# A change to a kernel

A Trainium2 kernel in raw Bass. Each change is traced through the code before it is run; then its result is given, and at the end why.

## The inputs

From the reference program:

~~~python
kernel_name = 'mk_prb_d2_jaxref_r8_1b3f9f'
~~~

The reference program's inputs, by name, type and shape:

~~~text
L0_attn_seq: float32 [4, 256, 256]
L0_attn_w_norm: float32 [256]
L0_attn_w_qkv: float32 [256, 6144]
L0_attn_w_out: float32 [2048, 256]
L0_attn_pm: float32 [2, 32, 16, 64]
L0_ffn_weight: float32 [256, 256]
L0_ffn_bias: float32 [256]
L0_ffn_ln_gamma: float32 [256]
L0_ffn_ln_beta: float32 [256]
L1_attn_w_qkv: float32 [2560, 256]
L1_attn_w_o: float32 [256, 2048]
L1_ffn_w_fc: float32 [1024, 256]
L1_ffn_w_proj: float32 [256, 1024]
~~~

## The kernel

This version passes the check below. Parts that the changes do not touch are left out, as marked.

~~~python
from contextlib import ExitStack
import numpy as np
import concourse.bass as bass
from concourse import mybir
F32 = mybir.dt.float32
F32R = mybir.dt.float32r
BF16 = mybir.dt.bfloat16
ALU = mybir.AluOpType
ACT = mybir.ActivationFunctionType
AX = mybir.AxisListType
P = 128
B, SEQ, DIM = 4, 256, 256
KC = DIM // P
H, DH = 32, 64
HKV = 4
HG = H // HKV
HC = H * DH // P
QKV1 = (H + 2 * HKV) * DH
FF = 4 * DIM
THETA = 10000.0
EPS_LN, EPS_BIT = 1e-5, 1e-6
EPS_RMS = float(np.finfo(np.float32).eps)
MAGIC = 1.5 * 2.0 ** 23
MASKED = -1e30
WQ0_PIECES = 4
RING = 6
ITS = B * HKV
UNITS = 6
C_ID, C_MASK, C_EVEN, C_ONE, C_QC, C_QS, C_KC, C_KS = (P * i for i in range(8))
C_ALL = 8 * P
# ... lines 31 to 41 left out
        sin = np.sin(ang).astype(np.float32)
# ... lines 43 to 49 left out
ORDER = ([("wq0T", j) for j in range(HC // 2)] + [("yT0", b) for b in range(B)]
# ... lines 51 to 54 left out
RING_QKV = 5
assert len(ORDER) % RING == 0
UNIT = {key: n for n, key in enumerate(ORDER)}
RELEASES = {"yT0": "act", "ffn0T": "act", "wq0T": "act", "score0": "dve", "qkvT": "dve", "probT0": "act",
            "out0": "dve", "fcT": "act", "projT": "act", "yT1": "dve"}
HI = {u: sum(w in ("qkvT", "yT1") for w, _ in ORDER[:n + 1]) for u, n in UNIT.items()}
def released(engine, n):
    return sum(RELEASES[what] == engine for what, _ in ORDER[:n + 1])
def build(nc, seq, w_qkv0, w_out0, pm, w_ffn0, bias0, w_qkv1, w_o1, w_fc, w_proj, vec, const, out):
    with ExitStack() as ctx:
        def sb(name, shape, dt=F32):
            return ctx.enter_context(nc.sbuf_tensor(name, shape, dt))
        def sem(name):
            return ctx.enter_context(nc.semaphore(name))
        bank = [ctx.enter_context(nc.psum_tensor(f"bank{i}", [P, 512], F32)) for i in range(8)]
# ... lines 70 to 91 left out
        def at(name, offset, shape, dt=F32):
            ends[0] = max(ends[0], offset + 4 * int(np.prod(shape[1:])))
            return nc.alloc_sbuf_tensor_at(name, shape, dt, offset=base + offset)
        K = 1024
# ... lines 96 to 109 left out
        kT = [at(f"kT{i}", 104 * K + 2 * K * i, [P, 2, SEQ], F32R) for i in range(2)]
        k_nat = at("k_nat", 108 * K, [P, 2, 2, 2, DH])
        rope_k = at("rope_k", 110 * K, [P, 2, 2, DH])
# ... lines 113 to 156 left out
        f_fac, f_fc, f_gelu, f_norm, f_y, f_T, f_hi, f_lo, f_out, f_add = (
            sem("f_" + n) for n in ("fac", "fc", "gelu", "norm", "y", "T", "hi", "lo", "out", "add"))
        sh_full, sh_hi, sh_done = sem("sh_full"), sem("sh_hi"), sem("sh_done")
        full = {6: sem("full6"), 7: sem("full7")}
        free = {6: sem("free6"), 7: sem("free7")}
        qn_done, kn_done = sem("qn_done"), sem("kn_done")
        s_full, s_max, s_exp, t_full, t_hi, t_lo, pv_done = (sem(n) for n in
                                                             ("s_full", "s_max", "s_exp", "t_full", "t_hi", "t_lo", "pv_done"))
        v_hi, rs_done, s_norm, o_hi, o_done = sem("v_hi"), sem("rs_done"), sem("s_norm"), sem("o_hi"), sem("o_done")
        stored = sem("stored")
        block = ctx.enter_context(nc.Block())
        FILLS = {7: ["q0", "kv", "qT0", "qT2", "wo0"], 6: ["q1", "qT1", "qT3", "kT", "wo1"]}
        BEFORE, FIRST, INNER, LAST, AFTER = range(5)
        def fills(it):
            return it * 5 + 3
        def place(what, it, kind):
            b = 7 if what in FILLS[7] else 6
            there = [w for w in FILLS[b] if (w[0:2] == "wo" and kind in (INNER, LAST, AFTER))
                     or (w[0] in "qk" and kind in (BEFORE, FIRST, INNER))]
            before = {BEFORE: 0, FIRST: 4, LAST: fills(ITS - 1), AFTER: fills(ITS - 1) + 1}
            return b, (before[kind] if kind in before else fills(it)) + there.index(what)
        def iterations(engine, iteration):
            iteration(0, 0, FIRST)
            with engine.Fori(0, (ITS - B) // B) as i:
                for n in range(1, B + 1):
                    iteration(i * B + n, n % B, INNER)
            for n in (ITS - 3, ITS - 2, ITS - 1):
                iteration(n, n % B, LAST if n == ITS - 1 else INNER)
        def unit_heads(u):
            return (4, 4 * u, P) if u < 2 else (2, 2 * (u - 2), 2 * P)
        def head_places(u, par):
            heads, h, _ = unit_heads(u)
            c = 1 if u >= 2 else 0
            for odd in range(2):
                rows = slice(DH * odd, DH * odd + DH)
                yield (bank[4 + u % 2][rows, 0:P * heads].rearrange("p (j s q) -> p j s q", s=2, q=P)[:, :, odd, :],
                       *(oT[par][w][rows, h // 2:(h + heads) // 2, P * c:P * c + P] for w in range(2)))
        TILES = 8
        STEPS = TILES + 4
        SHADE = [("qkvT", j) for j in range(RING_QKV, QKV1 // 256)] + [("woT", j) for j in range(HC // 2)]
        SHADE_QKV = QKV1 // 256 - RING_QKV
        SHADE_STEPS = {0: (0, 1), 1: (2, 3), 2: (4, 5), 3: (6, 7), 4: (8, 9), 5: (10, 11), 6: (12,)}
        PROJECT_STEPS = {7: ("q0", "q1"), 8: ("kv",)}
        TURN_STEPS = {9: ("qT0", "qT1"), 10: ("qT2", "qT3"), 11: ("kT",)}
        def shade_places(n):
            what, j = SHADE[n]
            src = bank[6 + n % 2][:, :].rearrange("p (k n) -> p k n", k=2)
            if what == "qkvT":
                return [w[:, :, 256 * j:256 * j + 256] for w in qkvT], src
            return [w[:, 2 * j:2 * j + 2, :] for w in woT], src
        @block.sync
        def _(sp):
# ... lines 209 to 227 left out
            for b, w in ((7, "wo0"), (6, "wo1")):
                sp.wait_ge(free[b], place(w, ITS, AFTER)[1] + 1)
            sp.dma_start(out.rearrange("b (p e) d -> p b e d", e=2), x[:, :, :, :]).then_inc(stored, 16)
            sp.wait_ge(stored, 16)
        @block.scalar
        def _(act):
            act.dma_start(vecs[:, :, :], vec).then_inc(ld["vec"], 16)
            act.dma_start(m0[2 * H:2 * H + 1, :], bias0.rearrange("(a n) -> a n", a=1)).then_inc(ld["bias"], 16)
            def unit(what, j=0):
                n = UNIT[(what, j)]
                act.wait_ge(filled, n + 1)
                return bank[n % RING]
# ... lines 240 to 268 left out
            def fc_T(j):
                ps = unit("fcT", j)
                nc.scalar.activation(fcT[:, :, 256 * j:256 * j + 256], ps[:, :].rearrange("p (k n) -> p k n", k=KC),
                                     ACT.Identity, bias=neg_magic[:, 0:1]).then_inc(rel["act"], 1)
# ... lines 273 to 276 left out
            def qkv_hi(j):
                ps = unit("qkvT", j)
                nc.scalar.activation(qkvT[0][:, :, 256 * j:256 * j + 256], ps[:, :].rearrange("p (k n) -> p k n", k=KC),
                                     ACT.Copy).then_inc(hi_done, 1)
            def y1_hi(b):
                ps = unit("yT1", b)[:, :].rearrange("p (k e t) -> p k t e", k=KC, e=2)
                for k in range(KC):
                    ins = nc.scalar.activation(xT[0][:, k, SEQ * b:SEQ * b + SEQ].rearrange("p (t e) -> p t e", e=2),
                                               ps[:, k, :, :], ACT.Copy)
                ins.then_inc(hi_done, 1)
            for what, j in ORDER[UNIT[("fcT", 2)]:UNIT[("yT1", 2)]]:
# ... lines 288 to 298 left out
                elif what == "yT1":
                    y1_hi(j)
            def copy_q(c, it, kind):
                b, n = place(f"q{c}", it, kind)
                act.wait_ge(full[b], n + 1)
                if kind != BEFORE:
                    act.wait_ge(qn_done, it * 2 + c + 1)
                nc.scalar.activation(q_raw[:, c, :], bank[b][:, :], ACT.Copy).then_inc(free[b], 1)
            def hi_lo_T(what, it, kind, par):
                b, n = place(what, it, kind)
                act.wait_ge(full[b], n + 1)
                if what == "kT":
                    dst = kT[par][:, :, :]
                    src = bank[b][:, :].rearrange("p (s t) -> p s t", s=2)
                else:
                    j = int(what[2])
                    c, h = j // 2, 4 * (j % 2)
                    dst = qT[par][:, h:h + 4, P * c:P * c + P]
                    src = bank[b][:, :].rearrange("p (h t) -> p h t", h=4)
                nc.scalar.activation(dst, src, ACT.Copy).then_inc(free[b], 1)
            def gelu(t):
                act.wait_ge(f_fc, t + 1)
                for half in range(2):
                    ins = nc.scalar.activation(ffn_h[t][:, 512 * half:512 * half + 512],
                                               bank[2 * (t % 2) + half][:, :], ACT.Gelu, scale=ffac[:, t, 0:1])
                ins.then_inc(f_gelu, 1)
            def hidden_hi(t, half):
                if 0 <= t < TILES:
                    act.wait_ge(f_T, 2 * t + half + 1)
                    nc.scalar.activation(hT[t % 2][0][:, 4 * half:4 * half + 4, :],
                                         bank[4][:, :].rearrange("p (k n) -> p k n", k=4),
                                         ACT.Copy).then_inc(f_hi, 1)
            def hidden_y(t):
                act.wait_ge(f_norm, t + 1)
                nc.scalar.activation(ffn_h[t][:, :], ffn_h[t][:, :], ACT.Identity, bias=ffac[:, t, 4:5],
                                     scale=ffac[:, t, 3:4]).then_inc(f_y, 1)
            act.wait_ge(f_fac, 1)
            for step in range(STEPS):
# ... lines 337 to 345 left out
                for n in SHADE_STEPS.get(step, ()):
                    act.wait_ge(sh_full, n + 1)
                    (hi, _), src = shade_places(n)
                    nc.scalar.activation(hi, src, ACT.Copy).then_inc(sh_hi, 1)
                if step == min(PROJECT_STEPS):
                    copy_q(0, -1, BEFORE)
# ... lines 352 to 354 left out
            def probs(it, u, par, kind):
                n = it * UNITS + u
                if u >= 3 or kind != FIRST:
                    act.wait_ge(t_full, n - 2)
                act.wait_ge(s_max, n + 1)
                heads, h, wide = unit_heads(u)
                h += 8 * (u >= 2)
                for j in range(heads):
                    ins = nc.scalar.activation(prob[u % 3][:, wide * j:wide * j + wide], bank[u % 2][:, wide * j:wide * j + wide],
                                               ACT.Exp, bias=neg_max[par][:, h + j:h + j + 1],
                                               accum_out=sums[par][:, h + j:h + j + 1])
                ins.then_inc(s_exp, 1)
            def probs_T(it, u, early=False):
                n = it * UNITS + u
                act.wait_ge(t_full, n + 1)
                if not early:
                    act.wait_ge(pv_done, n - 1)
                nc.scalar.activation(probT[u % 2][0][:, :], bank[2 + u % 2][:, :], ACT.Copy).then_inc(t_hi, 1)
            def heads_hi(it, u, par, first=False):
                act.wait_ge(pv_done, it * UNITS + u + 1)
                if u == 0 and not first:
                    for b in (6, 7):
                        act.wait_ge(full[b], fills(it))
                for src, hi, _ in head_places(u, par):
                    ins = nc.scalar.activation(hi, src, ACT.Copy)
                ins.then_inc(o_hi, 1)
            def iteration(it, b_it, kind):
                par = b_it % 2
                for u in range(UNITS):
                    if u >= 2:
                        probs_T(it, u - 2, early=kind == FIRST and u < 4)
                    elif kind != FIRST:
                        probs_T(it - 1, u + 4)
                    probs(it, u, par, kind)
                    if u in (0, 1) and kind != LAST:
                        copy_q(u, it, kind)
                    if u >= 3:
                        heads_hi(it, u - 3, par, first=kind == FIRST)
                    elif kind != FIRST:
                        heads_hi(it - 1, u + 3, 1 - par)
                    if kind != LAST:
                        for what in {3: ("qT0", "qT1"), 4: ("qT2", "qT3"), 5: ("kT",)}.get(u, ()):
                            hi_lo_T(what, it, kind, 1 - par)
            iterations(act, iteration)
            for u in (4, 5):
# ... lines 400 to 403 left out
        def _(pool):
            pool.memset(blk_k[:, :], 0.0).then_inc(zeroed, 1)
            pool.memset(blk_v[:, :], 0.0).then_inc(zeroed, 1)
            pool.wait_ge(zeroed, 2)
            pool.memset(probT0[2 * H:2 * H + 1, :], 1.0).then_inc(zeroed, 1)
            pool.wait_ge(zeroed, 3)
            pool.memset(neg_half[:, :, :], -0.5).then_inc(zeroed, 1)
            pool.wait_ge(zeroed, 4)
            def root(a, n):
                pool.wait_ge(root_in, n)
                pool.tensor_tensor(a, a, neg_half[:, 0:a.shape[1], 0:a.shape[2]], ALU.pow).then_inc(root_out, 1)
            def own(ins, n):
                ins.then_inc(s_pool, 1)
                pool.wait_ge(s_pool, n)
            root(tok[:, 0:1, :], 1)
            root(tok[:, 4:5, :], 2)
            for b in range(B):
                root(tok[:, 0:2, 2 * b:2 * b + 2], b + 3)
            OWN = 5
            def queries(it, kind, n):
                for c in range(2):
                    b, m = place(f"q{c}", it, kind)
                    pool.wait_ge(free[b], m + 1)
                    if c == 0 and kind != BEFORE:
                        if kind == FIRST:
                            pool.wait_ge(full[6], place("kT", -1, BEFORE)[1] + 1)
                            pool.wait_ge(full[7], place("qT2", -1, BEFORE)[1] + 1)
                        else:
                            pool.wait_ge(full[6], fills(it))
                            pool.wait_ge(full[7], fills(it))
                    hi, lo = (q_nat[:, c, :, s, :] for s in range(2))
                    q, a, z = (t[:, c, :].rearrange("p (h d) -> p h d", h=HG) for t in (q_raw, rope_a, rope_b))
                    cos = cst[:, C_QC + DH * c:C_QC + DH * c + DH].rearrange("p (a n) -> p a n", a=1).to_broadcast([P, HG, DH])
                    sin = cst[:, C_QS + DH * c:C_QS + DH * c + DH].rearrange("p (a n) -> p a n", a=1)
                    half = DH // 2
                    pool.tensor_tensor(a, q, cos, ALU.mult)
                    for s in range(2):
                        dst, src = slice(half * s, half * s + half), slice(half * (1 - s), half * (1 - s) + half)
                        ins = pool.tensor_tensor(z[:, :, dst], q[:, :, src], sin[:, :, dst].to_broadcast([P, HG, half]), ALU.mult)
                    own(ins, n + 2 * c + 1)
                    pool.tensor_tensor(hi.bitcast(F32R), a, z, ALU.add)
                    own(pool.tensor_tensor(a, a, z, ALU.add), n + 2 * c + 2)
                    pool.tensor_tensor(lo, a, hi, ALU.subtract).then_inc(qn_done, 1)
            def keys(it, kind, n):
                b, m = place("kv", it, kind)
                pool.wait_ge(free[b], m + 1)
                k1, k2 = rope_k[:, 0, :, :], rope_k[:, 1, :, :]
                for w in range(2):
                    pool.tensor_tensor(k_nat[:, 0, :, w, :].bitcast(F32R), k1, k2, ALU.add)
                own(pool.tensor_tensor(k1, k1, k2, ALU.add), n + 5)
                for w in range(2):
                    ins = pool.tensor_tensor(k_nat[:, 1, :, w, :], k1, k_nat[:, 0, :, w, :], ALU.subtract)
                ins.then_inc(kn_done, 1)
            def prepare(it, kind, n):
                queries(it, kind, n)
                keys(it, kind, n)
            for step in range(TILES + 1):
                if step >= 1:
                    root(ffac[:, step - 1:step, 1:2], step + B + 2)
            pool.wait_ge(ld["rope"], 16)
            prepare(-1, BEFORE, 0)
            prepare(0, FIRST, OWN)
# ... lines 466 to 469 left out
        def _(dve):
            count = [0]
            def link(ins):
                count[0] += 1
                ins.then_inc(s_dve, 1)
                dve.wait_ge(s_dve, count[0])
            def ask(dst, src, eps):
                dve.tensor_scalar(dst, src, eps, None, ALU.add).then_inc(root_in, 1)
            def unit(what, j=0):
                n = UNIT[(what, j)]
                dve.wait_ge(filled, n + 1)
                return bank[n % RING]
            def layer_stats(tiles):
                for t in tiles:
                    ins = dve.bn_stats(stats[:, t, :], x[:, t // 2, t % 2, :])
                link(ins)
                for t in tiles:
                    ins = dve.bn_aggr(mv[:, t, :], stats[:, t, :])
                link(ins)
# ... lines 489 to 497 left out
            layer_stats(range(8))
            dve.tensor_scalar(rc, var, 1.0 + EPS_LN, EPS_LN * EPS_LN, ALU.mult, ALU.add).then_inc(root_in, 1)
            link(dve.tensor_scalar(ms, var, EPS_LN, None, ALU.add))
            link(dve.reciprocal(ms, ms))
# ... lines 502 to 504 left out
            link(dve.tensor_scalar(ms, ms, EPS_RMS, None, ALU.add))
            dve.tensor_tensor(f1, ms, c, ALU.mult).then_inc(root_in, 1)
            for n, (name, w) in enumerate((("ffn0", nat_ffn0), ("fc", nat_fc))):
                dve.wait_ge(ld[name], 16)
# ... lines 509 to 515 left out
            def ternary(w, inverse):
                link(dve.tensor_scalar(w, w, inverse, 1.0, ALU.mult, ALU.min))
                return dve.tensor_scalar(w, w, -1.0, MAGIC, ALU.max, ALU.add)
            dve.wait_ge(g_mm, HC // 2)
            dve.tensor_copy(gT[:, :], bank[6][0:2 * H, 0:DIM]).then_inc(gT_done, 1)
            dve.wait_ge(ld["proj"], 16)
            dve.tensor_reduce(wsum[:, 2:3], nat_proj[:, :, :], AX.XY, ALU.add, apply_absolute_value=True).then_inc(sum_in, 1)
            dve.wait_ge(sum_out, 1)
            dve.tensor_scalar(winv[:, 0:1], bank[7][:, 0:1], 1.0 / (DIM * DIM), 1e-5, ALU.mult, ALU.add)
# ... lines 525 to 560 left out
            def qkv_lo(j):
                ps = unit("qkvT", j)
                at = slice(256 * j, 256 * j + 256)
                dve.wait_ge(hi_done, HI[("qkvT", j)])
                dve.tensor_tensor(qkvT[1][:, :, at], ps[:, :].rearrange("p (k n) -> p k n", k=KC),
                                  qkvT[0][:, :, at].bitcast(F32), ALU.subtract).then_inc(rel["dve"], 1)
            def y1_lo(b):
                ps = unit("yT1", b)[:, :].rearrange("p (k e t) -> p k t e", k=KC, e=2)
                dve.wait_ge(hi_done, HI[("yT1", b)])
                for k in range(KC):
                    at = slice(SEQ * b, SEQ * b + SEQ)
                    ins = dve.tensor_tensor(xT[1][:, k, at].rearrange("p (t e) -> p t e", e=2), ps[:, k, :, :],
                                            xT[0][:, k, at].bitcast(F32).rearrange("p (t e) -> p t e", e=2), ALU.subtract)
                ins.then_inc(rel["dve"], 1)
            def norm1(b):
                dve.wait_ge(root_out, b + 3)
                for t in (2 * b, 2 * b + 1):
                    ins = dve.tensor_scalar(y1[:, b, t % 2, :], x[:, b, t % 2, :], mean[:, t:t + 1], r[:, t:t + 1],
                                            ALU.subtract, ALU.mult)
                ins.then_inc(y1_done, 1)
            for what, b in ORDER[UNIT[("out0", 0)]:UNIT[("yT1", 2)]]:
# ... lines 582 to 585 left out
                else:
                    ps = unit("out0", b)
                    dve.tensor_tensor(x[:, b, :, :], x[:, b, :, :], ps[:, :].rearrange("p (e n) -> p e n", e=2),
                                      ALU.add).then_inc(rel["dve"], 1)
                    dve.wait_ge(rel["dve"], released("dve", UNIT[("out0", b)]))
                    layer_stats((2 * b, 2 * b + 1))
# ... lines 592 to 602 left out
            link(dve.tensor_tensor(c, c, f1, ALU.mult))
            dve.tensor_scalar(ffac[:, :, 0], c, wscale[:, 1:2], None, ALU.mult).then_inc(f_fac, 1)
            def hidden_stats(t):
                dve.wait_ge(f_gelu, t + 1)
                dve.bn_stats(fstat[:, t, 0:6], ffn_h[t][:, 0:512])
                link(dve.bn_stats(fstat[:, t, 6:12], ffn_h[t][:, 512:1024]))
                link(dve.bn_aggr(fmv[:, t, :], fstat[:, t, :]))
                fm, fv = fmv[:, t, 0:1], fmv[:, t, 1:2]
                ask(ffac[:, t, 1:2], fv, EPS_BIT)
                link(dve.reciprocal(ffac[:, t, 2:3], fv))
                link(dve.tensor_tensor(ffac[:, t, 2:3], ffac[:, t, 2:3], fv, ALU.mult))
            def hidden_factors(t):
                dve.wait_ge(root_out, t + B + 3)
                link(dve.tensor_scalar(ffac[:, t, 3:4], ffac[:, t, 1:2], ffac[:, t, 2:3], wscale[:, 2:3], ALU.mult, ALU.mult))
                dve.tensor_scalar(ffac[:, t, 4:5], ffac[:, t, 3:4], fmv[:, t, 0:1], -1.0, ALU.mult, ALU.mult).then_inc(f_norm, 1)
            def hidden_lo(t, half):
                dve.wait_ge(f_hi, 2 * t + half + 1)
                dve.tensor_tensor(hT[t % 2][1][:, 4 * half:4 * half + 4, :], bank[4][:, :].rearrange("p (k n) -> p k n", k=4),
                                  hT[t % 2][0][:, 4 * half:4 * half + 4, :].bitcast(F32), ALU.subtract).then_inc(f_lo, 1)
            def ffn_add(t):
                dve.wait_ge(f_out, t + 1)
                dve.tensor_tensor(x[:, t // 2, t % 2, :], x[:, t // 2, t % 2, :], bank[5][:, 0:DIM],
                                  ALU.add).then_inc(f_add, 1)
            def rope_kv(it, kind, par):
                b, n = place("kv", it, kind)
                dve.wait_ge(full[b], n + 1)
                if kind != BEFORE:
                    dve.wait_ge(kn_done, it + 1)
                kv = bank[b][:, 0:2 * P].rearrange("p (c w d) -> p c w d", c=2, w=2)
                cos = cst[:, C_KC:C_KC + P].rearrange("p (c d) -> p c d", c=2)
                sin = cst[:, C_KS:C_KS + P].rearrange("p (c s d) -> p c s d", c=2, s=2)
                twice = [P, 2, 2, DH]
                val = kv[:, :, 1, :].rearrange("p c (a d) -> p c a d", a=1).to_broadcast(twice)
                hi, lo = (v[par][:, :, s, :].rearrange("p c (t d) -> p c t d", t=2) for s in range(2))
                dve.tensor_copy(hi, val).then_inc(v_hi, 1)
                dve.tensor_tensor(rope_k[:, 0, :, :], kv[:, :, 0, :], cos, ALU.mult)
                for s in range(2):
                    d = DH // 2
                    dve.tensor_tensor(rope_k[:, 1, :, d * s:d * s + d], kv[:, :, 0, d * (1 - s):d * (1 - s) + d],
                                      sin[:, :, s, :], ALU.mult)
                dve.wait_ge(v_hi, it + 2)
                dve.tensor_tensor(lo, val, hi.bitcast(F32), ALU.subtract).then_inc(free[b], 1)
            for step in range(STEPS):
                t = step - 3
# ... lines 647 to 659 left out
                for n in SHADE_STEPS.get(step, ()):
                    dve.wait_ge(sh_hi, n + 1)
                    (hi, lo), src = shade_places(n)
                    dve.tensor_tensor(lo, src, hi.bitcast(F32), ALU.subtract).then_inc(sh_done, 1)
                if "kv" in PROJECT_STEPS.get(step, ()):
                    dve.wait_ge(ld["rope"], 16)
                    rope_kv(-1, BEFORE, 0)
            def maxima(it, u, par):
                dve.wait_ge(s_full, it * UNITS + u + 1)
                heads, h, _ = unit_heads(u)
                h += 8 * (u >= 2)
                dve.tensor_reduce(neg_max[par][:, h:h + heads], bank[u % 2][:, :].rearrange("p (h k) -> p h k", h=heads),
                                  AX.X, ALU.max, negate=True).then_inc(s_max, 1)
            def probs_lo(it, u):
                dve.wait_ge(t_hi, it * UNITS + u + 1)
                hi, lo = probT[u % 2]
                dve.tensor_tensor(lo[:, :], bank[2 + u % 2][:, :], hi[:, :].bitcast(F32), ALU.subtract).then_inc(t_lo, 1)
            def normalise(it, u, par):
                n = it * UNITS + u
                dve.wait_ge(s_exp, n + 1)
                heads, h, wide = unit_heads(u)
                h += 8 * (u >= 2)
                dve.reciprocal(rsum[par][:, h:h + heads], sums[par][:, h:h + heads]).then_inc(rs_done, 1)
                dve.wait_ge(rs_done, n + 1)
                for j in range(heads):
                    a = prob[u % 3][:, wide * j:wide * j + wide]
                    ins = dve.tensor_scalar(a, a, rsum[par][:, h + j:h + j + 1], None, ALU.mult)
                ins.then_inc(s_norm, 1)
            def heads_lo(it, u, par):
                dve.wait_ge(o_hi, it * UNITS + u + 1)
                for src, hi, lo in head_places(u, par):
                    ins = dve.tensor_tensor(lo, src, hi.bitcast(F32), ALU.subtract)
                ins.then_inc(o_done, 1)
            def add_out(e, it, kind, b_last):
                b, n = place(f"wo{e}", it, kind)
                dve.wait_ge(full[b], n + 1)
                dst = x[:, b_last, e, :]
                dve.tensor_tensor(dst, dst, bank[b][:, 0:DIM], ALU.add).then_inc(free[b], 1)
            def iteration(it, b_it, kind):
                par = b_it % 2
                for u in range(UNITS):
                    maxima(it, u, par)
                    if u >= 1:
                        normalise(it, u - 1, par)
                    elif kind != FIRST:
                        normalise(it - 1, 5, 1 - par)
                    if u >= 2:
                        probs_lo(it, u - 2)
                    elif kind != FIRST:
                        probs_lo(it - 1, u + 4)
                    if u >= 3:
                        heads_lo(it, u - 3, par)
                    elif kind != FIRST:
                        heads_lo(it - 1, u + 3, 1 - par)
                    if u == 2 and kind != LAST:
                        rope_kv(it, kind, 1 - par)
                if kind != FIRST:
                    add_out(0, it, kind, (b_it - 1) % B)
                    add_out(1, it, kind, (b_it - 1) % B)
            iterations(dve, iteration)
# ... lines 720 to 727 left out
        def _(pe):
            def ring(what, j=0):
                n = UNIT[(what, j)]
                if n >= RING:
                    engine = RELEASES[ORDER[n - RING][0]]
                    pe.wait_ge(rel[engine], released(engine, n - RING))
                return bank[n % RING]
            def transposes(ps, blocks):
                for j, a in enumerate(blocks):
                    ins = pe.transpose(ps[:, P * j:P * j + P], a, ident)
                return ins
# ... lines 739 to 746 left out
            def g_products(j):
                pe.wait_ge(rel["act"], released("act", UNIT[("wq0T", j)]))
                for c in (2 * j, 2 * j + 1):
                    ins = pe.matmul(bank[6][0:2 * H, 0:DIM], blk_k[:, 64 * c:64 * c + 64], wq0T[:, j % 4, DIM * (c % 2):DIM * (c % 2) + DIM],
                                    start=c == 0, stop=c == HC - 1)
                ins.then_inc(g_mm, 1)
# ... lines 753 to 770 left out
            pe.wait_ge(sum_in, 1)
            pe.matmul(bank[7][:, 0:3], ones, wsum[:, 0:3], start=True, stop=True).then_inc(sum_out, 1)
            pe.wait_ge(ld["wout"], 16)
            for c in range(HC):
# ... lines 775 to 788 left out
            def qkv_T(j):
                ps = ring("qkvT", j)
                transposes(ps, [nat_qkv[:, c, P * k:P * k + P] for k in range(KC) for c in (2 * j, 2 * j + 1)]).then_inc(filled, 1)
# ... lines 792 to 821 left out
            def y1_T(b):
                ps = ring("yT1", b)
                pe.wait_ge(y1_done, b + 1)
                transposes(ps, [y1[:, b, e, P * k:P * k + P] for k in range(KC) for e in range(2)]).then_inc(filled, 1)
# ... lines 826 to 833 left out
            def fc(t):
                if t >= 2:
                    pe.wait_ge(f_gelu, t - 1)
                col = SEQ * (t // 2) + t % 2
                for half in range(2):
                    n = 0
                    for k in range(KC):
                        for s in range(2):
                            ins = pe.matmul(bank[2 * (t % 2) + half][:, :], xT[s][:, k, col:col + 2 * P - 1:2],
                                            fcT[:, k, 512 * half:512 * half + 512], start=n == 0, stop=n == 3)
                            n += 1
                ins.then_inc(f_fc, 1)
            def hidden_T(t, half):
                pe.wait_ge(f_y, t + 1)
                if t or half:
                    pe.wait_ge(f_lo, 2 * t + half)
                transposes(bank[4], [ffn_h[t][:, P * k:P * k + P] for k in range(4 * half, 4 * half + 4)]).then_inc(f_T, 1)
            def proj(t):
                pe.wait_ge(f_lo, 2 * t + 2)
                if t >= 1:
                    pe.wait_ge(f_add, t)
                n = 0
                for k in range(FF // P):
                    for s in range(2):
                        ins = pe.matmul(bank[5][:, 0:DIM], hT[t % 2][s][:, k, :], projT[:, k, :],
                                        start=n == 0, stop=n == 2 * FF // P - 1)
                        n += 1
                ins.then_inc(f_out, 1)
            def shade_T(n):
                if n >= 2:
                    pe.wait_ge(sh_done, n - 1)
                what, j = SHADE[n]
                if what == "qkvT":
                    blocks = [nat_qkv[:, c, P * k:P * k + P] for k in range(KC) for c in (2 * j, 2 * j + 1)]
                else:
                    pe.wait_ge(ld["o"], 16)
                    blocks = [nat_o[:, k, P * c:P * c + P] for c in (2 * j, 2 * j + 1) for k in range(2)]
                transposes(bank[6 + n % 2], blocks).then_inc(sh_full, 1)
            W = [(0, 0), (1, 0), (0, 1)]
            def group_cols(w, k, it, what):
                g = (it + 1) // B
                if what == "q":
                    return w[:, k, bass.ds(g * (HG * DH), HG * DH)]
                kv = w[:, k, H * DH:QKV1].rearrange("p (w n) -> p w n", w=2)
                return kv[:, :, bass.ds(g * DH, DH)]
            def tokens(c, s, k, b_next):
                return xT[s][:, k, SEQ * b_next + P * c:SEQ * b_next + P * c + P]
            def project_q(c, it, kind, b_next):
                b, n = place(f"q{c}", it, kind)
                if n > 0 or kind == INNER:
                    pe.wait_ge(free[b], n)
                i = 0
                for s, w in W:
                    for k in range(KC):
                        ins = pe.matmul(bank[b][:, :], tokens(c, s, k, b_next), group_cols(qkvT[w], k, it, "q"), start=i == 0, stop=i == 5)
                        i += 1
                ins.then_inc(full[b], 1)
            def project_kv(it, kind, b_next):
                b, n = place("kv", it, kind)
                pe.wait_ge(free[b], n)
                for c in range(2):
                    i = 0
                    for s, w in W:
                        for k in range(KC):
                            ins = pe.matmul(bank[b][:, P * c:P * c + P].rearrange("p (w d) -> p w d", w=2), tokens(c, s, k, b_next),
                                            group_cols(qkvT[w], k, it, "kv"), start=i == 0, stop=i == 5)
                            i += 1
                ins.then_inc(full[b], 1)
            def turn(what, it, kind):
                b, n = place(what, it, kind)
                pe.wait_ge(free[b], n)
                if what == "kT":
                    pe.wait_ge(kn_done, it + 2)
                    blocks = [k_nat[:, s, c, :, :].rearrange("p w d -> p (w d)") for s in range(2) for c in range(2)]
                else:
                    j = int(what[2])
                    c, h = j // 2, 4 * (j % 2)
                    pe.wait_ge(qn_done, it * 2 + 2 + c + 1)
                    blocks = [q_nat[:, c, h + i, :, :].rearrange("p s d -> p (s d)") for i in range(4)]
                transposes(bank[b], blocks).then_inc(full[b], 1)
            pe.wait_ge(rel["act"], released("act", len(ORDER) - 1))
            pe.wait_ge(rel["dve"], released("dve", UNIT[("yT1", 1)]))
            for step in range(STEPS):
                t = step - 3
                if t == 0:
                    pe.wait_ge(rel["dve"], released("dve", len(ORDER) - 1))
                if 0 <= t < TILES:
                    hidden_T(t, 0)
# ... lines 922 to 932 left out
                for what in PROJECT_STEPS.get(step, ()):
                    if what == "kv":
                        project_kv(-1, BEFORE, 0)
                    else:
                        pe.wait_ge(sh_done, len(SHADE))
                        project_q(int(what[1]), -1, BEFORE, 0)
                for what in TURN_STEPS.get(step, ()):
                    turn(what, -1, BEFORE)
            def scores(it, u, par, kind):
                if u == 0:
                    for b in (6, 7):
                        pe.wait_ge(free[b], 4 if kind == FIRST else fills(it) - 1)
                if u >= 2 or kind != FIRST:
                    pe.wait_ge(s_exp, it * UNITS + u - 1)
                elif u == 0:
                    pe.wait_ge(f_gelu, TILES)
                ps = bank[u % 2]
                heads, h, keys = unit_heads(u)
                c = 1 if u >= 2 else 0
                for j in range(heads):
                    for s in range(2):
                        pe.matmul(ps[:, keys * j:keys * j + keys], qT[par][:, h + j, P * c:P * c + P], kT[par][:, s, 0:keys],
                                  start=j == 0 and s == 0, stop=False, skip_group_check=True)
                diag = ps[:, :].rearrange("p (h k) -> p h k", h=heads)[:, :, P * c:P * c + P]
                pe.matmul(diag, ident_b[:, :], mask_b[:, 0:heads, :], start=False, stop=True,
                          skip_group_check=True).then_inc(s_full, 1)
            def prob_T(it, u, early=False):
                n = it * UNITS + u
                pe.wait_ge(s_norm, n + 1)
                if not early:
                    pe.wait_ge(t_lo, n - 1)
                transposes(bank[2 + u % 2], [prob[u % 3][:, P * j:P * j + P] for j in range(4)]).then_inc(t_full, 1)
            def heads_out(it, u, par, first=False):
                n = it * UNITS + u
                pe.wait_ge(t_lo, n + 1)
                if not first:
                    pe.wait_ge(o_done, n - 1)
                elif u == 0:
                    pe.wait_ge(f_add, TILES)
                elif u == 2:
                    pe.wait_ge(o_done, 1)
                chunks = 1 if u < 2 else 2
                ps = bank[4 + u % 2][:, 0:512 // chunks]
                i = 0
                for k in range(chunks):
                    for w, s in W:
                        p = probT[u % 2][s][:, :].rearrange("p (h k q) -> p h k q", k=chunks, q=P)[:, :, k, :]
                        ins = pe.matmul(ps.rearrange("p (h q) -> p h q", q=P), v[par][:, k, w, :], p,
                                        start=i == 0, stop=i == 3 * chunks - 1)
                        i += 1
                ins.then_inc(pv_done, 1)
            def project_out(e, it, kind, par):
                b, n = place(f"wo{e}", it, kind)
                pe.wait_ge(free[b], n)
                pe.wait_ge(o_done, it * UNITS)
                g = (it - 1) // B
                i = 0
                for s, w in W:
                    for j in range(4):
                        rhs = woT[w][:, bass.ds(g * 4 + j, 1), :].rearrange("p a n -> p (a n)")
                        ins = pe.matmul(bank[b][:, 0:DIM], oT[par][s][:, j, e:e + 2 * P - 1:2], rhs, start=i == 0, stop=i == 11)
                        i += 1
                ins.then_inc(full[b], 1)
            def iteration(it, b_it, kind):
                par = b_it % 2
                for u in range(UNITS):
                    scores(it, u, par, kind)
                    if u == 0 and kind != LAST:
                        project_q(0, it, kind, (b_it + 1) % B)
                    if u >= 2:
                        prob_T(it, u - 2, early=kind == FIRST and u < 4)
                    elif kind != FIRST:
                        prob_T(it - 1, u + 4)
                    if u >= 3:
                        heads_out(it, u - 3, par, first=kind == FIRST)
                    elif kind != FIRST:
                        heads_out(it - 1, u + 3, 1 - par)
                    if kind != LAST:
                        if u == 1:
                            project_q(1, it, kind, (b_it + 1) % B)
                        if u == 2:
                            project_kv(it, kind, (b_it + 1) % B)
                        for what in {3: ("qT0", "qT1"), 4: ("qT2", "qT3"), 5: ("kT",)}.get(u, ()):
                            turn(what, it, kind)
                    if u == 5 and kind != FIRST:
                        project_out(0, it, kind, 1 - par)
                        project_out(1, it, kind, 1 - par)
                if kind == FIRST:
                    pe.wait_ge(free[6], place("kT", it, kind)[1] + 1)
                    pe.wait_ge(free[7], place("qT2", it, kind)[1] + 1)
            pe.wait_ge(const_done, 1)
            iterations(pe, iteration)
            prob_T(ITS - 1, 4)
# ... lines 1026 to 1031 left out
_INS = ["L0_attn_seq", "L0_attn_w_qkv", "L0_attn_w_out", "L0_attn_pm", "L0_ffn_weight", "L0_ffn_bias",
        "L1_attn_w_qkv", "L1_attn_w_o", "L1_ffn_w_fc", "L1_ffn_w_proj"]
_VECS = ["L0_ffn_ln_gamma", "L0_ffn_ln_beta", "L0_attn_w_norm"]
def kernel(**inputs):
# ... lines 1036 to 1039 left out
    for name in _INS:
        a = np.ascontiguousarray(inputs[name])
        arrays[f"in_{name}_dram"] = a
        args.append(nc.dram_tensor(f"in_{name}_dram", a.shape, mybir.dt.from_np(a.dtype), kind="ExternalInput").ap())
    arrays["vec_dram"] = np.ascontiguousarray(np.stack([np.asarray(inputs[n]).reshape(KC, P) for n in _VECS]).transpose(2, 0, 1))
    args.append(nc.dram_tensor("vec_dram", (P, len(_VECS), KC), F32, kind="ExternalInput").ap())
    arrays["const_dram"] = constants()
    args.append(nc.dram_tensor("const_dram", (P, C_ALL), F32, kind="ExternalInput").ap())
    args.append(nc.dram_tensor("out_0_dram", (B, SEQ, DIM), F32, kind="ExternalOutput").ap())
# ... lines 1049 to 1052 left out
~~~

## The check

Each version is built for the chip and then run in the instruction-level simulator with its race detector on. The run must end, and the outputs must be finite and agree with the reference within bounds. A version can fail by a data race, a semaphore race, a deadlock, NaN or inf, wrong values, a read of memory that it has not written, or a refusal by the build. The simulator fills memory that was never written with NaN and refuses most reads of bytes that still belong to an earlier tile.

## Change 1, to the kernel above

~~~diff
--- before.py
+++ after.py
@@ -165,16 +165,19 @@
         v_hi, rs_done, s_norm, o_hi, o_done = sem("v_hi"), sem("rs_done"), sem("s_norm"), sem("o_hi"), sem("o_done")
         stored = sem("stored")
         block = ctx.enter_context(nc.Block())
-        FILLS = {7: ["q0", "kv", "qT0", "qT2", "wo0"], 6: ["q1", "qT1", "qT3", "kT", "wo1"]}
+        FILLS = {7: ["q0", "kv", "qT0", "kT", "wo0", "qT2"], 6: ["q1", "qT1", "wo1", "qT3"]}
+        PROJECT_UNITS = {0: "q0", 1: "kv", 2: "q1"}
+        TURN_UNITS = {3: ("qT0", "qT1"), 4: ("kT",), 5: ("qT2", "qT3")}
         BEFORE, FIRST, INNER, LAST, AFTER = range(5)
-        def fills(it):
-            return it * 5 + 3
+        def present(b, kind):
+            return [w for w in FILLS[b] if (w[0:2] == "wo" and kind in (INNER, LAST, AFTER))
+                    or (w[0] in "qk" and kind in (BEFORE, FIRST, INNER))]
+        def fills(b, it):
+            return (it - 1) * len(FILLS[b]) + 2 * len(present(b, BEFORE))
         def place(what, it, kind):
             b = 7 if what in FILLS[7] else 6
-            there = [w for w in FILLS[b] if (w[0:2] == "wo" and kind in (INNER, LAST, AFTER))
-                     or (w[0] in "qk" and kind in (BEFORE, FIRST, INNER))]
-            before = {BEFORE: 0, FIRST: 4, LAST: fills(ITS - 1), AFTER: fills(ITS - 1) + 1}
-            return b, (before[kind] if kind in before else fills(it)) + there.index(what)
+            before = {BEFORE: 0, FIRST: len(present(b, BEFORE)), LAST: fills(b, ITS - 1), AFTER: fills(b, ITS - 1) + 1}
+            return b, (before[kind] if kind in before else fills(b, it)) + present(b, kind).index(what)
         def iterations(engine, iteration):
             iteration(0, 0, FIRST)
             with engine.Fori(0, (ITS - B) // B) as i:
@@ -197,7 +200,7 @@
         SHADE_QKV = QKV1 // 256 - RING_QKV
         SHADE_STEPS = {0: (0, 1), 1: (2, 3), 2: (4, 5), 3: (6, 7), 4: (8, 9), 5: (10, 11), 6: (12,)}
         PROJECT_STEPS = {7: ("q0", "q1"), 8: ("kv",)}
-        TURN_STEPS = {9: ("qT0", "qT1"), 10: ("qT2", "qT3"), 11: ("kT",)}
+        TURN_STEPS = {9: ("qT0", "qT1"), 10: ("kT",), 11: ("qT2", "qT3")}
         def shade_places(n):
             what, j = SHADE[n]
             src = bank[6 + n % 2][:, :].rearrange("p (k n) -> p k n", k=2)
@@ -374,7 +377,7 @@
                 act.wait_ge(pv_done, it * UNITS + u + 1)
                 if u == 0 and not first:
                     for b in (6, 7):
-                        act.wait_ge(full[b], fills(it))
+                        act.wait_ge(full[b], fills(b, it))
                 for src, hi, _ in head_places(u, par):
                     ins = nc.scalar.activation(hi, src, ACT.Copy)
                 ins.then_inc(o_hi, 1)
@@ -386,14 +389,14 @@
                     elif kind != FIRST:
                         probs_T(it - 1, u + 4)
                     probs(it, u, par, kind)
-                    if u in (0, 1) and kind != LAST:
-                        copy_q(u, it, kind)
+                    if u in (0, 2) and kind != LAST:
+                        copy_q(u // 2, it, kind)
                     if u >= 3:
                         heads_hi(it, u - 3, par, first=kind == FIRST)
                     elif kind != FIRST:
                         heads_hi(it - 1, u + 3, 1 - par)
                     if kind != LAST:
-                        for what in {3: ("qT0", "qT1"), 4: ("qT2", "qT3"), 5: ("kT",)}.get(u, ()):
+                        for what in TURN_UNITS.get(u, ()):
                             hi_lo_T(what, it, kind, 1 - par)
             iterations(act, iteration)
             for u in (4, 5):
@@ -420,17 +423,17 @@
             for b in range(B):
                 root(tok[:, 0:2, 2 * b:2 * b + 2], b + 3)
             OWN = 5
-            def queries(it, kind, n):
-                for c in range(2):
+            def queries(part, it, kind, n):
+                for c in (part,):
                     b, m = place(f"q{c}", it, kind)
                     pool.wait_ge(free[b], m + 1)
-                    if c == 0 and kind != BEFORE:
+                    if kind != BEFORE:
                         if kind == FIRST:
-                            pool.wait_ge(full[6], place("kT", -1, BEFORE)[1] + 1)
-                            pool.wait_ge(full[7], place("qT2", -1, BEFORE)[1] + 1)
+                            for b in (6, 7):
+                                pool.wait_ge(full[b], len(present(b, BEFORE)) - 1 + c)
                         else:
-                            pool.wait_ge(full[6], fills(it))
-                            pool.wait_ge(full[7], fills(it))
+                            for b in (6, 7):
+                                pool.wait_ge(full[b], fills(b, it) - 1 + c)
                     hi, lo = (q_nat[:, c, :, s, :] for s in range(2))
                     q, a, z = (t[:, c, :].rearrange("p (h d) -> p h d", h=HG) for t in (q_raw, rope_a, rope_b))
                     cos = cst[:, C_QC + DH * c:C_QC + DH * c + DH].rearrange("p (a n) -> p a n", a=1).to_broadcast([P, HG, DH])
@@ -440,9 +443,9 @@
                     for s in range(2):
                         dst, src = slice(half * s, half * s + half), slice(half * (1 - s), half * (1 - s) + half)
                         ins = pool.tensor_tensor(z[:, :, dst], q[:, :, src], sin[:, :, dst].to_broadcast([P, HG, half]), ALU.mult)
-                    own(ins, n + 2 * c + 1)
+                    own(ins, n + 3 * c + 1)
                     pool.tensor_tensor(hi.bitcast(F32R), a, z, ALU.add)
-                    own(pool.tensor_tensor(a, a, z, ALU.add), n + 2 * c + 2)
+                    own(pool.tensor_tensor(a, a, z, ALU.add), n + 3 * c + 2)
                     pool.tensor_tensor(lo, a, hi, ALU.subtract).then_inc(qn_done, 1)
             def keys(it, kind, n):
                 b, m = place("kv", it, kind)
@@ -450,13 +453,14 @@
                 k1, k2 = rope_k[:, 0, :, :], rope_k[:, 1, :, :]
                 for w in range(2):
                     pool.tensor_tensor(k_nat[:, 0, :, w, :].bitcast(F32R), k1, k2, ALU.add)
-                own(pool.tensor_tensor(k1, k1, k2, ALU.add), n + 5)
+                own(pool.tensor_tensor(k1, k1, k2, ALU.add), n + 3)
                 for w in range(2):
                     ins = pool.tensor_tensor(k_nat[:, 1, :, w, :], k1, k_nat[:, 0, :, w, :], ALU.subtract)
                 ins.then_inc(kn_done, 1)
             def prepare(it, kind, n):
-                queries(it, kind, n)
+                queries(0, it, kind, n)
                 keys(it, kind, n)
+                queries(1, it, kind, n)
             for step in range(TILES + 1):
                 if step >= 1:
                     root(ffac[:, step - 1:step, 1:2], step + B + 2)
@@ -711,7 +715,7 @@
                         heads_lo(it, u - 3, par)
                     elif kind != FIRST:
                         heads_lo(it - 1, u + 3, 1 - par)
-                    if u == 2 and kind != LAST:
+                    if u == 1 and kind != LAST:
                         rope_kv(it, kind, 1 - par)
                 if kind != FIRST:
                     add_out(0, it, kind, (b_it - 1) % B)
@@ -939,9 +943,9 @@
                 for what in TURN_STEPS.get(step, ()):
                     turn(what, -1, BEFORE)
             def scores(it, u, par, kind):
-                if u == 0:
+                if u == 0 or u == 2:
                     for b in (6, 7):
-                        pe.wait_ge(free[b], 4 if kind == FIRST else fills(it) - 1)
+                        pe.wait_ge(free[b], (len(present(b, BEFORE)) if kind == FIRST else fills(b, it)) - (u == 0))
                 if u >= 2 or kind != FIRST:
                     pe.wait_ge(s_exp, it * UNITS + u - 1)
                 elif u == 0:
@@ -997,8 +1001,12 @@
                 par = b_it % 2
                 for u in range(UNITS):
                     scores(it, u, par, kind)
-                    if u == 0 and kind != LAST:
-                        project_q(0, it, kind, (b_it + 1) % B)
+                    if kind != LAST:
+                        what = PROJECT_UNITS.get(u, "")
+                        if what == "kv":
+                            project_kv(it, kind, (b_it + 1) % B)
+                        elif what:
+                            project_q(int(what[1]), it, kind, (b_it + 1) % B)
                     if u >= 2:
                         prob_T(it, u - 2, early=kind == FIRST and u < 4)
                     elif kind != FIRST:
@@ -1007,19 +1015,12 @@
                         heads_out(it, u - 3, par, first=kind == FIRST)
                     elif kind != FIRST:
                         heads_out(it - 1, u + 3, 1 - par)
-                    if kind != LAST:
-                        if u == 1:
-                            project_q(1, it, kind, (b_it + 1) % B)
-                        if u == 2:
-                            project_kv(it, kind, (b_it + 1) % B)
-                        for what in {3: ("qT0", "qT1"), 4: ("qT2", "qT3"), 5: ("kT",)}.get(u, ()):
-                            turn(what, it, kind)
                     if u == 5 and kind != FIRST:
                         project_out(0, it, kind, 1 - par)
                         project_out(1, it, kind, 1 - par)
-                if kind == FIRST:
-                    pe.wait_ge(free[6], place("kT", it, kind)[1] + 1)
-                    pe.wait_ge(free[7], place("qT2", it, kind)[1] + 1)
+                    if kind != LAST:
+                        for what in TURN_UNITS.get(u, ()):
+                            turn(what, it, kind)
             pe.wait_ge(const_done, 1)
             iterations(pe, iteration)
             prob_T(ITS - 1, 4)
~~~

### Trace

1. The hunks, in order.
 - FILLS reorders the uses of banks 7 and 6. `present`, per-bank `fills(b, it)` and a new `place` give the thresholds of `full` and `free`.
 - PROJECT_UNITS and TURN_UNITS are new. TURN_STEPS swaps kT with qT2/qT3.
 - heads_hi waits on `fills(b, it)`.
 - Scalar: `copy_q(1)` moves from u=1 to u=2 (q_raw, free[6]); the turns use TURN_UNITS.
 - Pool: `queries` is split by part, with new `full` thresholds and s_pool ticks. The order is now q0, keys, q1.
 - Vector: `rope_kv` moves from u=2 to u=1 (v, rope_k, v_hi, free[7]).
 - Tensor: `scores` waits on `free` at u=0 and u=2.
 - Tensor: projections move directly behind `scores`: kv at u=1, q1 at u=2. Turns go behind project_out, and the closing waits of FIRST are removed.

2. Numbers for `place`. Bank 7 has 5 fills in BEFORE, 5 in FIRST and 6 in INNER. Bank 6 has 3, 3 and 4. So fills(7,it)=6it+4 and fills(6,it)=4it+2. At it=1 these are 10=5+5 and 6=3+3. With ITS=16, LAST starts at 94 and 62, where `present` holds only wo; AFTER adds one, so `place("wo0", ITS, AFTER)` is 95. The counts agree.

3. Does tensor issue order match FILLS? Bank 7 in INNER: q0 (u=0), kv (u=1), qT0 (u=3), kT (u=4), wo0 (u=5), then qT2 (u=5). This matches, because project_out now precedes the turns. Bank 6: q1 (u=2), qT1 (u=3), wo1, qT3 (u=5). This matches too. BEFORE gives q0, kv, qT0, kT, qT2 through steps 7 to 11, also a match. Each fill waits for `free[b]` >= n, so increments from Scalar and Vector on one `free` are serialised. No threshold can be met by the wrong increment.

4. Pool. The s_pool ticks are q0: n+1, n+2; keys: n+3; q1: n+4, n+5. They run in order and total OWN=5. Can queries(0) overwrite q_nat[:,0] too early? For FIRST it waits full[7]>=4 (q0, kv, qT0, kT) and full[6]>=2 (q1, qT1), so both readers of part 0 are finished. kT, the reader of k_nat, is covered as well before keys follows. Part 1 waits 5 and 3, which includes qT2 and qT3. For INNER at it=1 the values are 9 and 5, then 10 and 6: again kT/qT1 and then qT2/qT3. In later trips, full>=fills-1 includes wo0/wo1 and everything before them. The rebinding of `b` inside the loop is harmless, since `b` is not used afterwards.

5. copy_q. `act.wait_ge(qn_done, it * 2 + c + 1)`: with the Pool order q0, q1 per iteration, it=0 c=0 needs 1 and c=1 needs 2. Both name the previous use of that q_raw part. Turns need `it*2+2+c+1`: 3 and 4 at it=0. kT needs kn_done>=it+2, and keys lies between them on Pool. Consistent.

6. scores. At u=0 INNER, free[7]>=fills-1 covers qT0 and kT, and free[6]>=fills-1 covers qT1. Units 0 and 1 read only c=0 queries plus kT. From u=2 the c=1 columns are read, and `free[b] >= fills(b, it)` then covers qT2 and qT3. In FIRST the values are 4/2 and 5/3. This also stands in for the removed closing waits: those at it=0 named kT and qT2, while now scores(1,0) waits 9 and 5 and scores(1,2) waits 10 and 6. No query operand is read early.

7. Deadlock at u=5? The turn qT2 waits until add_out(0) frees wo0. Vector reaches add_out after normalise(4), probs_lo(3) and heads_lo(2). Their tensor sources, prob_T(3) and heads_out(2), are issued before project_out. Scalar does heads_hi(2) before it waits for qT2. add_out(1) needs wo1, issued directly after wo0 and before the turns. No cycle. At u=1, Vector waits for kv, which tensor issues after scores(it,1); that needs s_exp of the previous iteration's last unit, exp work that Scalar did already. project_kv also needs free q0, which Scalar gives at u=0. No cycle.

8. oT: heads_hi(it,0) overwrites oT[par], last read by project_out during it-1. The wait full[b]>=fills(b,it) counts all fills of it-1, wo0 and wo1 included. Closed.

9. The moved write of v. In `rope_kv(it, kind, 1 - par)`, `dve.tensor_copy(hi, val)` writes v[1-par], and later `lo` as well. Who still reads v[1-par]? Tensor runs `heads_out(it - 1, u + 3, 1 - par)` at u=0, 1 and 2, reading `v[par][:, k, w, :]` with par argument 1-par. These are the same buffer: it-1 and it+1 share a parity.
 Take it=1, par=1. rope_kv(1) writes v[0]. heads_out(0,3), (0,4) and (0,5) read v[0] at u=0, 1 and 2.

10. What orders them? Before the change, project_kv stood behind heads_out(it-1,5) in u=2. Tensor matmuls complete in program order, so `full[7]` reaching kv's count proved that read finished. Now the tensor order at it=1 is: scores(1), project_kv, prob_T(0,5), heads_out(0,4); then scores(2), project_q(1), prob_T(1,0), heads_out(0,5). The kv count (full[7]>=12) is reached before heads_out(0,5) is issued.
 Vector at u=1 runs maxima(1), normalise(1,0), probs_lo(0,5), heads_lo(0,4), rope_kv. heads_lo(0,4) waits o_hi>=5, hence pv_done>=5, which covers heads_out(0,4) only.

11. Could another wait in rope_kv cover unit 5? `kn_done >= it+1` is 2, from keys(0), which is older. `v_hi` is Vector's own. `full[7]` is kv. None follows pv_done 6. In the other direction, heads_out(0,5) waits t_lo>=6, and Vector increments that in probs_lo(0,5), before rope_kv. o_done is asked for at n-1=4, also earlier. free[7] for q0 and kv does not involve rope_kv(1). So tensor may read v[0] before, during or after Vector replaces it with iteration 2's values.

12. Does FIRST hide it? At it=0 the target is v[1], which has no earlier reader. The first exposed trip is it=1, and every later INNER trip repeats it. LAST skips rope_kv. The left-out allocation of `v` is not seen, but the indices alone fix the aliasing between it-1 and it+1.

13. Weighing. Fill numbering, Pool ticks, query and key operands and progress all hold. The fault is the unordered write to v[1-par] by Vector against the matmuls of heads_out(it-1,5). With the race detector on, it should be reported at it=1 whatever the timing. Wrong values are possible but secondary. The forecast is a data race in SBUF.

Verdict before the run: it fails with a data race (chance of passing: 3 in 100).

### Result

The version failed with a data race.

~~~text
RaceCondition: Single-core race (core 0)
WRITE(v0_103) without proper synchronization with prior op READ(v0_103) which is PE instruction #747, but this WRITE is only synchronized with PE instructions through #729.
Prior Instruction I-3662 :  PE Matmult out=[dt.float32@bank5_set:[[512, 128], [1, 256]]] in=[dt.float32r@probT1_lo_95_set:[[512, 128], [256, 2], [1, 128]], dt.float32r@v0_103_set:[[512, 128], [1, 128]]] start_tensor_calc=False stop_tensor_calc=False tile_size=(128, 128) tile_position=(0, 0) 
Current Instruction I-1925 : DVE TensorCopy wait:S[kn_done]>=R[DVE_tmp_1922] out=[dt.float32r@v0_103_set:[[512, 128], [256, 2], [1, 128]]] in=[dt.float32@bank7_set+64:[[512, 128], [128, 2], [0, 2], [1, 64]]]  update:S[v_hi]++1
~~~

## Trying a fix

Steps 9 to 11 found it: PE #747 reads v0_103 and probT1_lo_95 into bank5_set, as heads_out(0,5) does, and I-1925 is rope_kv(1)'s DVE TensorCopy. PE is covered only through #729. The moved Vector call needs pv_done 6 at it=1, generally it*UNITS; waiting there keeps both moves.

~~~diff
--- before.py
+++ after.py
@@ -633,4 +633,6 @@
                 if kind != BEFORE:
                     dve.wait_ge(kn_done, it + 1)
+                if kind == INNER:
+                    dve.wait_ge(pv_done, it * UNITS)
                 kv = bank[b][:, 0:2 * P].rearrange("p (c w d) -> p c w d", c=2, w=2)
                 cos = cst[:, C_KC:C_KC + P].rearrange("p (c d) -> p c d", c=2)
~~~

The wait precedes both writes of v, so all six heads_out of it-1 are finished. Tensor can reach unit 5 meanwhile: s_norm for prob_T(it,0), t_lo it*UNITS and o_done it*UNITS-2 come before rope_kv on Vector, and scores(it,2) and q1 need nothing later from it. FIRST needs no wait. The main risk is another fault in the left-out lines, hidden by this early stop, or the extra register expression inside Fori. Chance of passing: 88 in 100.

The patched version passed the check.

The pass fits the forecast: with `pv_done` at `it * UNITS`, both writes of `v` follow unit 5, so the patch cures the fault; it was not run on a chip. It gives up overlap: the wait also stands before the three `rope_k` products, which do not touch `v`, and holds Vector's later work until `heads_out(it-1,5)` is finished. No other printed place needs mending.

## Why change 1 failed

The rule comes from the code's indices: a write to `v[1-par]` must follow every `heads_out` of it-1, and a count reached earlier in Tensor's order proves nothing about unit 5.

In the earlier passing kernel, `project_kv` followed `heads_out(it-1,5)` in PE order, so `full[7]` covered the read.

The Trainium skill's overview says engines run in parallel and meet only through semaphores, and calls unsynced access to the same memory a real hazard. A chip could therefore mix the next iteration's values into unit 5 (not run).

The trace in hindsight. Steps 9 and 10 decided it and hold: the shared parity of it-1 and it+1, and a kv count of 12 reached before `heads_out(0,5)` is issued. Step 10's limit on `heads_lo(0,4)` also fits the distance of 18 PE instructions in the message: 5 for scores, 6 for project_q, 4 transposes and 3 matmuls of unit 5. The failing run confirms the aliasing that step 12 took from the indices alone, since both operations name the same buffer. The patched version leaves the fill order, Pool order and scores waits of steps 2 to 6 alone, and its pass shows no second fault behind the first.

To carry over. When a producer is moved earlier on an in-order engine, list the reads by that engine which its completion count used to cover, and check each engine that overwrites the bytes of those reads after waiting on that count: it needs another wait that covers them.
